# A change to a kernel

A Trainium2 kernel in Tile for eight cores. Each change is traced through the code before it is run; then its result is given, and at the end why.

## The inputs

From the reference program:

~~~python
kernel_name = 'mk_flamingo_gated_d2_seqx_r8_54fc59'
~~~

The reference program's inputs, by name, type and shape, before any split over the cores:

~~~text
x: bfloat16 [8, 128, 256]
fside_S2_0: bfloat16 [128]
ctx_2048: bfloat16 [8, 128, 256]
mask_Bx1x2048_fk1: bfloat16 [8, 1, 256]
g_xattn: bfloat16 [2]
g_ffn: bfloat16 [2]
L0_xattn_k: bfloat16 [16, 256]
L0_ffn_kernel: bfloat16 [256, 256]
L0_ffn_bias: bfloat16 [256]
L1_xattn_Wq: bfloat16 [128, 128]
L1_xattn_bq: bfloat16 [128]
L1_xattn_Wk: bfloat16 [128, 128]
L1_xattn_bk: bfloat16 [128]
L1_xattn_Wv: bfloat16 [128, 128]
L1_xattn_bv: bfloat16 [128]
L1_ffn_gate_w: bfloat16 [8, 256]
L1_ffn_w_gate: bfloat16 [8, 256, 176]
L1_ffn_w_up: bfloat16 [8, 256, 176]
L1_ffn_w_down: bfloat16 [8, 176, 256]
L1_ffn_sw_gate: bfloat16 [256, 704]
L1_ffn_sw_up: bfloat16 [256, 704]
L1_ffn_sw_down: bfloat16 [704, 256]
L1_ffn_shared_gate_w: bfloat16 [256, 1]
~~~

## The kernel

This version passes the check below.

~~~python
import numpy as np
import ml_dtypes
import concourse.bass as bass
from concourse import mybir
BF = mybir.dt.bfloat16
F16 = mybir.dt.float16
F32 = mybir.dt.float32
I8 = mybir.dt.int8
ALU = mybir.AluOpType
ACT = mybir.ActivationFunctionType
AX = mybir.AxisListType
P = 128
D = 256
NH0, HD0 = 16, 8
NH1 = 16
NE, FI, FS = 8, 176, 704
OFF = 1536.0
EPS = 1e-5
def input_shard_spec():
    b = ("core_a", "core_b", "hbm")
    return {
        "x": (b, None, None),
        "ctx_2048": (b, None, None),
        "mask_Bx1x2048_fk1": (b, None, None),
    }
def _const_table():
    c = {}
    p = np.arange(P)
    c["exp"] = (p[:, None] % 32 == np.arange(256)[None, :] // 8).astype(float)
    c["tri"] = (p[:, None] + p[None, :] >= 127).astype(float)
    c["ex2"] = (p[:, None] % 16 == np.arange(P)[None, :] // 8).astype(float)
    c["m16"] = (p[:, None] // 16 == np.arange(8)[None, :]).astype(float)
    z = np.zeros((P, 240))
    for hh in range(2):
        for i in range(8):
            for j in range(8):
                z[hh * 64 + i * 8 + j, 112 + hh * 8 + j] = 1.0
    c["sel"] = z
    c["blk"] = (p[:, None] // 8 == p[None, :] // 8).astype(float)
    c["hm"] = ((p[:, None] // 8) % 4 == np.arange(4)[None, :]).astype(float)
    c["ones"] = np.ones((P, P))
    c["zero"] = np.zeros((P, P))
    off, o, cols = {}, 0, []
    for k, v in c.items():
        off[k] = (o, v.shape[1])
        o += v.shape[1]
        cols.append(v)
    return np.concatenate(cols, 1).astype(ml_dtypes.bfloat16), off
def kernel(tc, ins, outs):
    nc = tc.nc
    table, off = _const_table()
    cdram = nc.inline_tensor(table)
    with tc.sbuf_pool(name="work", bufs=1) as wp:
        def st(shape, dt, name, **kw):
            return wp.tile(shape, dt, name=name, **kw)
        every = st([P, 8, D], BF, "every")
        mine = st([P, D], BF, "mine")
        with tc.manual_schedule():
            _body(tc, nc, ins, st, off, cdram, mine)
        ov = outs[0][:, :, :].rearrange("r p f -> p r f")
        parts = [slice(n, n + 32) for n in range(0, P, 32)]
        with tc.collective(replica_groups=[list(range(8))], shared_outs=[every[:]], sems=len(parts)) as cc:
            for n, hf in enumerate(parts):
                cc.remote_dma_broadcast_einops(every[hf], mine[hf], remote_sem=cc.sems[n], repeat="R p f -> S p R f")
            for n, hf in enumerate(parts):
                cc.wait_inc(cc.sems[n], 16, acquire=[every[hf]])
        for hf in parts:
            nc.sync.dma_start(out=ov[hf], in_=every[hf])
def _body(tc, nc, ins, st, off, cdram, mine):
    V_, S_, G_, T_, SY = nc.vector, nc.scalar, nc.gpsimd, nc.tensor, nc.sync
    x_sb = st([P, D], BF, "x_sb")
    c_sb = st([P, D], BF, "c_sb")
    NC1 = off["sel"][0]
    cst = st([P, NC1], BF, "cst")
    cs2 = st([P, off["zero"][0] - NC1], BF, "cs2")
    T_sb = st([P, NH0, D], BF, "T_sb")
    skip = st([P, 1], BF, "skip")
    gts = st([P, 4], BF, "gts")
    kd = ins["L0_xattn_k"][:, :]
    kscr = nc.dram_tensor("kscr", [8, 384], BF)
    kern = st([P, 2, D], BF, "kern")
    b0 = st([P, D], BF, "b0")
    b0c = st([P, 2], BF, "b0c")
    wqkv = st([P, 3, P], BF, "wqkv")
    bqk = st([P, 2], BF, "bqk")
    bv = st([1, P], BF, "bv")
    ms16 = st([P, 2], BF, "ms16")
    mrow = st([1, D], BF, "mrow")
    gw = st([9, D], BF, "gw")
    wg = st([P, NE, 2, FI], BF, "wg")
    wu = st([P, NE, 2, FI], BF, "wu")
    sg = st([P, 2, FS], BF, "sg")
    su = st([P, 2, FS], BF, "su")
    wd = st([P, 11, D], BF, "wd")
    sd = st([P, 6, D], BF, "sd")
    gx, gf, bb, mk = ins["g_xattn"][:], ins["g_ffn"][:], ins["L0_ffn_bias"][:], ins["mask_Bx1x2048_fk1"][0, 0, :]
    def C(k):
        o, n = off[k]
        return cst[:, o : o + n] if o < NC1 else cs2[:, o - NC1 : o - NC1 + n]
    def load_T(h, src, base, step):
        SY.dma_start(out=T_sb[:, h : h + 4, :], in_=bass.AP(tensor=src.tensor, offset=base, ap=[[1, P], [step, 4], [1, D]]))
    SY.dma_start(out=x_sb[:], in_=ins["x"][0, :, :])
    S_.dma_start(out=c_sb[:], in_=ins["ctx_2048"][0, :, :])
    ks = kscr[:, :]
    SY.dma_start(out=b0[:], in_=bass.AP(tensor=bb.tensor, offset=0, ap=[[0, P], [1, D]]))
    load_T(4, kd, 4 * D - 127, D)
    SY.dma_start(out=cst[:], in_=cdram[:, 0:NC1])
    load_T(8, kd, 8 * D - 127, D)
    SY.dma_start(
        out=bass.AP(tensor=ks.tensor, offset=P, ap=[[4 * 384, 2], [384, 4], [1, D]]),
        in_=bass.AP(tensor=kd.tensor, offset=0, ap=[[12 * D, 2], [D, 4], [1, D]]))
    SY.dma_start(out=kscr[:, 0:P], in_=cdram[0:8, off["zero"][0] : off["zero"][0] + P])
    SY.dma_start(out=kern[:], in_=ins["L0_ffn_kernel"][:, :].rearrange("(c p) f -> p c f", p=P))
    SY.dma_start(out=cs2[:], in_=cdram[:, NC1 : off["zero"][0]])
    SY.dma_start(out=b0c[:], in_=bass.AP(tensor=bb.tensor, offset=0, ap=[[1, P], [P, 2]]))
    load_T(12, ks, 4 * 384 + 1, 384)
    load_T(0, ks, 1, 384)
    for n, k in enumerate(["L1_xattn_Wq", "L1_xattn_Wk", "L1_xattn_Wv"]):
        SY.dma_start(out=wqkv[:, n, :], in_=ins[k][:, :])
    SY.dma_start(out=bqk[:, 0:1], in_=ins["L1_xattn_bq"][:].rearrange("(p o) -> p o", o=1))
    SY.dma_start(out=bqk[:, 1:2], in_=ins["L1_xattn_bk"][:].rearrange("(p o) -> p o", o=1))
    SY.dma_start(out=ms16[:], in_=bass.AP(tensor=mk.tensor, offset=mk.offset, ap=[[1, P], [P, 2]]))
    SY.dma_start(out=bv[:], in_=ins["L1_xattn_bv"][:].rearrange("(o p) -> o p", o=1))
    SY.dma_start(out=gw[0:8, :], in_=ins["L1_ffn_gate_w"][:, :])
    SY.dma_start(out=gw[8:9, :], in_=ins["L1_ffn_shared_gate_w"][:, :].rearrange("d o -> o d"))
    SY.dma_start(out=mrow[:], in_=ins["mask_Bx1x2048_fk1"][0, :, :])
    for w, k in ((wg, "L1_ffn_w_gate"), (wu, "L1_ffn_w_up")):
        SY.dma_start(out=w[:].rearrange("p e c i -> p e (c i)"), in_=ins[k][:, :, :].rearrange("e (p c) i -> p e (c i)", c=2))
    SY.dma_start(out=sg[:], in_=ins["L1_ffn_sw_gate"][:, :].rearrange("(p c) i -> p c i", c=2))
    SY.dma_start(out=su[:], in_=ins["L1_ffn_sw_up"][:, :].rearrange("(p c) i -> p c i", c=2))
    SY.dma_start(out=sd[:, 0:5, :], in_=ins["L1_ffn_sw_down"][0 : 5 * P, :].rearrange("(c p) h -> p c h", p=P))
    SY.dma_start(out=sd[64:P, 5, :], in_=ins["L1_ffn_sw_down"][5 * P : FS, :])
    SY.dma_start(
        out=wd[:], in_=ins["L1_ffn_w_down"][:, :, :].rearrange("e i h -> (e i) h").rearrange("(c p) h -> p c h", p=P)
    )
    nhalf = st([P, 1], F32, "nhalf")
    V_.memset(nhalf[:], -0.5)
    warm = st([P, 1], F32, "warm")
    S_.preload_act_table_set("natural_log_exp_and_others")
    eps = st([P, 1], F32, "eps")
    V_.memset(eps[:], EPS)
    ident = st([P, P], BF, "ident")
    identf = st([P, P], F32, "identf")
    zz = st([P, 2 * D], BF, "zz")
    V_.memset(zz[:], 0.0)
    G_.memset(ident[:], 1.0)
    G_.affine_select(
        out=ident[:], in_=ident[:], pattern=[[-1, P]], compare_op=ALU.is_equal, fill=0.0, base=0, channel_multiplier=1)
    G_.dma_start(out=skip[:], in_=ins["fside_S2_0"][:].rearrange("(p o) -> p o", o=1))
    G_.dma_start(out=gts[:, 0:2], in_=bass.AP(tensor=gx.tensor, offset=0, ap=[[0, P], [1, 2]]))
    G_.dma_start(out=gts[:, 2:4], in_=bass.AP(tensor=gf.tensor, offset=0, ap=[[0, P], [1, 2]]))
    V_.tensor_copy(out=identf[:], in_=ident[:])
    ident = ident[:]
    dcol = st([1, 8, 10], BF, "dcol")
    V_.memset(dcol[:], 0.0)
    V_.memset(dcol[:, :, 8:9], 1.0)
    magic = st([P, 1], F32, "magic")
    V_.memset(magic[:], 1.0)
    row = st([1, 3, P], F16, "row")
    V_.memset(row[:, 0, :], 1.0)
    V_.memset(row[:, 1:3, :], -OFF)
    def chunks(ap):
        return ap.rearrange("p (c m) -> p c m", c=2)
    def pow_rstd(var, rs, scale, nm):
        ve = st([P, 1], F32, "ve" + nm)
        G_.tensor_scalar(out=ve[:], in0=var, scalar1=scale, scalar2=EPS, op0=ALU.mult, op1=ALU.add)
        G_.tensor_tensor(out=rs[:], in0=ve[:], in1=nhalf[:], op=ALU.pow)
    def act_rstd(ss, rs):
        S_.activation(out=rs[:], in_=ss[:], func=ACT.Ln, scale=1.0 / D, bias=eps[:])
        S_.activation(out=rs[:], in_=rs[:], func=ACT.Exp, scale=-0.5)
    with (
        tc.psum_pool(name="ps_t", bufs=1) as ps_t,
        tc.psum_pool(name="ps_y", bufs=2) as ps_y,
        tc.psum_pool(name="ps_w", bufs=2) as ps_w,
    ):
        spare = ps_t.tile([P, 2 * D], F32, name="spare", tag="d")
        def busy(n):
            for _ in range(n):
                T_.matmul(spare[:], zz[:, 0:P], zz[:], start=True, stop=True)
        busy(6)
        s6 = st([P, 6], F32, "s6")
        mv = st([P, 2], F32, "mv")
        V_.bn_stats(out=s6[:], in_=x_sb[:])
        V_.bn_aggr(out=mv[:], in_=s6[:])
        v = st([P, 2, P], F32, "v")
        V_.tensor_scalar(out=v[:], in0=chunks(x_sb[:])[:, :, ::-1], scalar1=mv[:, 0:1], scalar2=None, op0=ALU.subtract)
        am = st([P, 4], F32, "am")
        ami = st([P, 4], F32, "ami")
        V_.tensor_reduce(out=am[:, 2:3], in_=b0[:], axis=AX.X, op=ALU.max, apply_absolute_value=True)
        V_.tensor_scalar(out=am[:, 2:3], in0=am[:, 2:3], scalar1=1.0 / 127.0, scalar2=1e-35, op0=ALU.mult, op1=ALU.max)
        V_.reciprocal(out=ami[:, 2:3], in_=am[:, 2:3])
        r0 = st([P, 1], F32, "r0")
        sr = st([P, 1], F32, "sr")
        pow_rstd(mv[:, 1:2], r0, 1.0, "0")
        vc = st([P, 2, P], F32, "vc")
        vx = st([P, 2, P], F16, "vx")
        G_.tensor_tensor(out=vc[:], in0=v[:][:, :, ::-1], in1=chunks(c_sb[:]), op=ALU.mult)
        G_.tensor_tensor(out=sr[:], in0=skip[:], in1=r0[:], op=ALU.mult)
        G_.tensor_scalar(out=vx[:], in0=vc[:], scalar1=0.0, scalar2=sr[:], op0=ALU.add, op1=ALU.mult)
        gt = st([P, 4], F32, "gt")
        cT_ps = ps_t.tile([P, 2, P], BF, name="cT_ps", tag="a")
        cT = st([P, 2, P], BF, "cT")
        cr = st([P, 2, P], BF, "cr")
        S_.copy(out=cr[:], in_=chunks(c_sb[:])[:, :, ::-1])
        for c in range(2):
            T_.transpose(cT_ps[:, c, :], cr[:, c, :], ident)
        S_.copy(out=cT[:], in_=cT_ps[:])
        vT_ps = ps_t.tile([P, 2, P], F32, name="vT_ps", tag="b")
        for c in range(2):
            T_.transpose(vT_ps[:, c, :], v[:, c, :], identf[:])
        vT2 = spare[:, 0:D].rearrange("p (c a d) -> p c a d", c=2, a=4)
        for c in range(2):
            T_.transpose(spare[:, c * P : (c + 1) * P], v[:, c, :], identf[:])
        vTs = st([P, 2, 64], F32, "vTs")
        vTv = vTs[:].rearrange("p c (a d) -> p c a d", a=2)
        ex2 = st([P, P], F32, "ex2")
        rm = st([P, 8], F32, "rm")
        rx = st([P, 8], F32, "rx")
        S_.copy(out=ex2[:], in_=C("ex2"))
        S_.copy(out=vTv, in_=vT2[:, :, 0::3, :])
        x1r = st([P, 8, D], F32, "x1r")
        xps = {}
        def expand(t2):
            xps[t2] = xp = ps_w.tile([P, 2, D], F32, name="xp", tag="w")
            for n in range(2):
                eo = off["exp"][0] + n * P
                T_.matmul(xp[:, n, :], cst[16 * t2 : 16 * t2 + 32, eo : eo + P], c_sb[16 * t2 : 16 * t2 + 32, :], start=True, stop=True)
        def evac(t2):
            for n in range(2):
                S_.activation(out=x1r[:, t2 + n, :], in_=xps[t2][:, n, :], func=ACT.Copy, scale=rx[:, t2 + n : t2 + n + 1])
        expand(2)
        kv = st([P, 2, NH0, 8, 8], F16, "kv")
        def mkkv(eng, vT, h0, o, cc=(0, 1)):
            for c in cc:
                eng.tensor_tensor(
                    out=kv[:, c, h0 : h0 + 4, :, :],
                    in0=vT[:, c, o : o + 32].rearrange("p (h i) -> p h i", i=8).unsqueeze(3).to_broadcast([P, 4, 8, 8]),
                    in1=cT[:, c, h0 * 8 : h0 * 8 + 32].rearrange("p (h j) -> p h j", j=8).unsqueeze(2).to_broadcast([P, 4, 8, 8]),
                    op=ALU.mult)
        mkkv(V_, vT_ps, 4, 32, (0,))
        V_.tensor_scalar(out=rm[:], in0=C("m16"), scalar1=r0[:], scalar2=None, op0=ALU.mult)
        mkkv(V_, vT_ps, 4, 32, (1,))
        rx_ps = ps_t.tile([P, 8], F32, name="rx_ps", tag="a")
        T_.matmul(rx_ps[:], ex2[:], rm[:], start=True, stop=True)
        S_.copy(out=rx[:], in_=rx_ps[:])
        evac(2)
        S_.activation(out=gt[:], in_=gts[:], func=ACT.Exp, scale=2.0)
        Tt = st([P, 8, P], BF, "Tt")
        tri = C("tri").unsqueeze(1).to_broadcast([P, 4, P])
        V_.tensor_tensor(out=Tt[:, 0:4, :], in0=T_sb[:, 4:8, 0:P], in1=tri, op=ALU.mult)
        G_.tensor_tensor(out=Tt[:, 4:8, :], in0=T_sb[:, 8:12, 0:P], in1=tri, op=ALU.mult)
        mkkv(V_, vT_ps, 8, 64)
        mkkv(G_, vTs, 12, 32)
        mkkv(G_, vTs, 0, 0)
        yx = st([P, 8, D], F16, "yx")
        def conv(t, y_ps, n):
            for hh in range(2):
                h = 2 * t + hh
                o = y_ps[hh * 64 : hh * 64 + 64, n, :]
                l0 = kv[:, 0, h, :, :].rearrange("p i j -> p (i j)")
                l1 = kv[:, 1, h, :, :].rearrange("p i j -> p (i j)")
                if 4 <= h < 12:
                    tr = Tt[:, h - 4, :]
                    T_.matmul(o[:, 0:P], l0, tr, start=True, stop=False, skip_group_check=True)
                    T_.matmul(o[:, P:D], l0, T_sb[:, h, P:D], start=False, stop=False, skip_group_check=True)
                else:
                    tr = T_sb[:, h, 0:P]
                    T_.matmul(o, l0, T_sb[:, h, :], start=True, stop=False, skip_group_check=True)
                T_.matmul(o[:, P:D], l1, tr, start=False, stop=True, skip_group_check=True)
        def gate(t, y_ps, n):
            V_.tensor_tensor(out=yx[:, t, :], in0=y_ps[:, n, :], in1=x1r[:, t, :], op=ALU.mult)
        acc = ps_t.tile([P, D], F32, name="acc", tag="c")
        def gather(t, first=False, last=False):
            so = off["sel"][0] - NC1
            T_.matmul(acc[:], cs2[:, so + 112 - 16 * t : so + 240 - 16 * t], yx[:, t, :], start=first, stop=last)
        def y_tile():
            return ps_y.tile([P, 2, D], F32, name="y_ps")
        expand(4)
        evac(4)
        S_.activation(out=gt[:], in_=gt[:], func=ACT.Ln, bias=magic[:])
        ya = y_tile()
        conv(2, ya, 0)
        conv(3, ya, 1)
        S_ps = ps_t.tile([P, D], F32, name="S_ps", tag="b")
        T_.matmul(S_ps[:], C("blk"), vx[:].rearrange("p c m -> p (c m)"), start=True, stop=True)
        kT = ps_t.tile([P, 2, D], BF, name="kT", tag="a")
        for f in range(2):
            for c in range(2):
                T_.transpose(kT[:, f, c * P : (c + 1) * P], kern[:, c, f * P : (f + 1) * P], ident)
        yb = y_tile()
        conv(4, yb, 0)
        conv(5, yb, 1)
        expand(6)
        lnb = st([P, 1], F32, "lnb")
        S_.activation(out=lnb[:], in_=am[:, 2:3], func=ACT.Ln)
        evac(6)
        S_.activation(out=gt[:], in_=gt[:], func=ACT.Exp, scale=-1.0)
        z = st([P, D], F16, "z")
        gate(2, ya, 0)
        gate(3, ya, 1)
        V_.tensor_tensor(out=z[:], in0=S_ps[:], in1=c_sb[:], op=ALU.mult)
        gate(4, yb, 0)
        gate(5, yb, 1)
        expand(0)
        evac(0)
        S_.activation(out=gt[:], in_=gt[:], func=ACT.Identity, scale=-2.0, bias=magic[:])
        gather(2, first=True)
        T_.matmul(acc[:], ident, z[:], start=False, stop=False)
        ya = y_tile()
        conv(6, ya, 0)
        conv(7, ya, 1)
        gather(3)
        V_.tensor_reduce(out=am[:, 0:2], in_=kT[:], axis=AX.X, op=ALU.max, apply_absolute_value=True)
        V_.tensor_scalar(out=am[:, 0:2], in0=am[:, 0:2], scalar1=1.0 / 127.0, scalar2=1e-35, op0=ALU.mult, op1=ALU.max)
        V_.reciprocal(out=ami[:, 0:2], in_=am[:, 0:2])
        gate(6, ya, 0)
        gate(7, ya, 1)
        yb = y_tile()
        conv(0, yb, 0)
        conv(1, yb, 1)
        gather(4)
        gather(5)
        gather(6)
        gather(7)
        gate(0, yb, 0)
        gate(1, yb, 1)
        gather(0)
        gather(1, last=True)
        x1 = st([P, D], F32, "x1")
        sm1 = st([P, 1], F32, "sm1")
        nm1 = st([P, 1], F32, "nm1")
        xc = st([P, D + 1], F32, "xc")
        G_.memset(xc[:, D : D + 1], 1e-35)
        qt = st([P, 2, D], I8, "qt")
        for f in range(2):
            S_.activation(out=qt[:, f, :], in_=kT[:, f, :], func=ACT.Copy, scale=ami[:, f : f + 1])
        V_.scalar_tensor_tensor(out=x1[:], in0=acc[:], scalar=gt[:, 0:1], in1=x_sb[:], op0=ALU.mult, op1=ALU.add, accum_out=sm1[:])
        V_.tensor_scalar(out=nm1[:], in0=sm1[:], scalar1=-1.0 / D, scalar2=None, op0=ALU.mult)
        qb = st([P, 2], I8, "qb")
        qbi = st([P, 2], BF, "qbi")
        G_.tensor_scalar(out=qb[:], in0=b0c[:], scalar1=ami[:, 2:3], scalar2=-127.0, op0=ALU.mult, op1=ALU.max)
        G_.tensor_copy(out=qbi[:], in_=qb[:])
        kq = st([P, 2, D], F16, "kq")
        for f in range(2):
            G_.tensor_scalar(out=kq[:, f, :], in0=qt[:, f, :], scalar1=am[:, f : f + 1], scalar2=0.0, op0=ALU.mult, op1=ALU.add)
        wT_ps = ps_w.tile([P, 3, P], BF, name="wT_ps", tag="w")
        for n in range(3):
            T_.transpose(wT_ps[:, n, :], wqkv[:, n, :], ident)
        busy(2)
        wT = st([P, 3, P], BF, "wT")
        S_.copy(out=wT[:], in_=wT_ps[:])
        k_ps = ps_w.tile([P, D], F32, name="k_ps", tag="w")
        T_.matmul(k_ps[:], wT[:, 1, :], c_sb[:], start=True, stop=True)
        busy(2)
        rs1 = st([P, 1], F32, "rs1")
        vs1 = st([P, 1], F32, "vs1")
        sq = st([P, D], F32, "sq")
        S_.activation(out=sq[:], in_=x1[:], func=ACT.Square, bias=nm1[:], accum_out=vs1[:])
        sd1 = st([P, 1], F32, "sd1")
        S_.activation(out=sd1[:], in_=vs1[:], func=ACT.Ln, scale=1.0 / D, bias=eps[:])
        sb1 = st([P, 1], F32, "sb1")
        S_.activation(out=sb1[:], in_=sd1[:], func=ACT.Exp, scale=0.5, bias=lnb[:])
        S_.activation(out=rs1[:], in_=sd1[:], func=ACT.Exp, scale=-0.5)
        xcc = st([P, D], F32, "xcc")
        V_.tensor_scalar(out=xc[:, 0:D], in0=x1[:], scalar1=nm1[:], scalar2=1.0 / 127.0, op0=ALU.add, op1=ALU.mult)
        G_.tensor_scalar(out=xcc[:], in0=x1[:], scalar1=nm1[:], scalar2=1.0, op0=ALU.add, op1=ALU.mult)
        a0 = st([P, 4], F32, "a0")
        V_.tensor_reduce(out=a0[:, 0:1], in_=xc[:], axis=AX.X, op=ALU.max, apply_absolute_value=True)
        V_.reciprocal(out=a0[:, 1:2], in_=a0[:, 0:1])
        hl = st([P, 2], BF, "hl")
        iv = st([P, 1], F32, "iv")
        G_.tensor_tensor(out=iv[:], in0=sb1[:], in1=a0[:, 1:2], op=ALU.mult)
        G_.tensor_copy(out=hl[:, 0:1], in_=iv[:])
        G_.tensor_tensor(out=hl[:, 1:2], in0=iv[:], in1=hl[:, 0:1], op=ALU.subtract)
        G_.tensor_scalar(out=a0[:, 2:3], in0=a0[:, 0:1], scalar1=rs1[:], scalar2=gt[:, 2:3], op0=ALU.mult, op1=ALU.mult)
        b0_ps = ps_w.tile([2, D], F32, name="b0_ps", tag="w")
        for c in range(2):
            T_.matmul(b0_ps[:, c * P : (c + 1) * P], qbi[:, c : c + 1].to_broadcast([P, 2]), ident, start=True, stop=True)
        b0r = st([2, D], BF, "b0r")
        S_.copy(out=b0r[:], in_=b0_ps[:])
        kqp = ps_t.tile([P, 2, D], F32, name="kqp", tag="a")
        for f in range(2):
            for c in range(2):
                T_.matmul(kqp[:, c, f * P : (f + 1) * P], kq[:, f, c * P : (c + 1) * P], ident, start=True, stop=True)
        kqd = st([P, 2, D], F16, "kqd")
        S_.copy(out=kqd[:], in_=kqp[:])
        q0 = st([P, D], F16, "q0")
        V_.tensor_scalar(out=q0[:], in0=xcc[:], scalar1=a0[:, 1:2], scalar2=OFF, op0=ALU.mult, op1=ALU.add)
        qT_ps = ps_t.tile([P, 2, P], F32, name="qT_ps", tag="b")
        qT = st([P, 2, P], BF, "qT")
        T_.matmul(qT_ps[:], row[:, 0, :], row[:, 1:3, :], start=True, stop=False, skip_group_check=True)
        busy(2)
        for c in range(2):
            T_.matmul(qT_ps[:, c, :], q0[:, c * P : (c + 1) * P], ident, start=False, stop=True, skip_group_check=True)
        ivr = st([2, P], BF, "ivr")
        T_.matmul(spare[0:2, 0:P], hl[:], ident, start=True, stop=True)
        S_.copy(out=ivr[:], in_=spare[0:2, 0:P])
        V_.tensor_scalar(out=qT[:], in0=qT_ps[:], scalar1=127.0, scalar2=-127.0, op0=ALU.min, op1=ALU.max)
        y2 = ps_t.tile([P, D], F32, name="y2", tag="c")
        for c in range(2):
            T_.matmul(y2[:], qT[:, c, :], kqd[:, c, :], start=(c == 0), stop=False)
        T_.matmul(y2[:], ivr[:], b0r[:], start=False, stop=True)
        yb16 = st([P, D], BF, "yb16")
        yq = st([P, D], I8, "yq")
        e0 = st([P, 3], F32, "e0")
        V_.tensor_scalar(out=yb16[:], in0=y2[:], scalar1=1.0 / 127.0, scalar2=1e-35, op0=ALU.mult, op1=ALU.max, accum_out=e0[:, 0:1])
        V_.reciprocal(out=e0[:, 1:2], in_=e0[:, 0:1])
        bqkf = st([P, 2], F32, "bqkf")
        hmf = st([P, 2, 4], F32, "hmf")
        ms = st([P, 2], F32, "ms")
        tmr = st([1, D], BF, "tmr")
        negm = st([1, D], BF, "negm")
        V = st([P, 2, NH1, 10], F16, "V")
        G_.tensor_copy(out=ms[:], in_=ms16[:])
        G_.tensor_copy(out=bqkf[:], in_=bqk[:])
        G_.tensor_copy(out=hmf[:, 0, :], in_=C("hm"))
        G_.tensor_scalar(out=hmf[:, 1, :], in0=hmf[:, 0, :], scalar1=bqkf[:, 1:2], scalar2=None, op0=ALU.mult)
        G_.tensor_tensor(out=e0[:, 2:3], in0=e0[:, 0:1], in1=a0[:, 2:3], op=ALU.mult)
        V_.tensor_scalar(out=yq[:], in0=y2[:], scalar1=e0[:, 1:2], scalar2=0.0, op0=ALU.mult, op1=ALU.max)
        x2 = st([P, D], F32, "x2")
        s62 = st([P, 6], F32, "s62")
        mv2 = st([P, 2], F32, "mv2")
        nm2 = mv2[:, 0:1]
        V_.scalar_tensor_tensor(out=x2[:], in0=yq[:], scalar=e0[:, 2:3], in1=x1[:], op0=ALU.mult, op1=ALU.add)
        V_.bn_stats(out=s62[:], in_=x2[:])
        V_.bn_aggr(out=mv2[:], in_=s62[:])
        ones = C("ones")
        v_ps = ps_w.tile([P, 2, P], F32, name="v_ps", tag="w")
        for c in range(2):
            T_.matmul(v_ps[:, c, :], c_sb[:, c * P : (c + 1) * P], wT[:, 2, :], start=True, stop=False)
            T_.matmul(v_ps[:, c, :], ones[0:1, :], bv[:], start=False, stop=True)
        km = st([P, 4, D], F16, "km")
        for j in range(4):
            S_.activation(out=km[:, j, :], in_=k_ps[:], func=ACT.Identity, scale=hmf[:, 0, j : j + 1], bias=hmf[:, 1, j : j + 1])
        for c in range(2):
            S_.activation(
                out=V[:, c, :, 0:8], in_=v_ps[:, c, :].rearrange("p (h d) -> p h d", d=8), func=ACT.Copy, scale=ms[:, c : c + 1])
            G_.tensor_copy(out=V[:, c, :, 8:9], in_=ms[:, c : c + 1].unsqueeze(2).to_broadcast([P, NH1, 1]))
        busy(8)
        gT_ps = ps_w.tile([P, 2, 10], BF, name="gT_ps", tag="w")
        for c in range(2):
            T_.transpose(gT_ps[:, c, 0:9], gw[:, c::2], ident[0:9, 0:9])
        busy(3)
        n2 = st([P, D], F16, "n2")
        rs2 = st([P, 1], F32, "rs2")
        wqr = st([P, P], F16, "wqr")
        gwT = st([P, 2, 9], BF, "gwT")
        S_.activation(out=rs2[:], in_=mv2[:, 1:2], func=ACT.Ln, bias=eps[:])
        S_.activation(out=rs2[:], in_=rs2[:], func=ACT.Exp, scale=-0.5)
        V_.tensor_scalar(out=n2[:], in0=x2[:], scalar1=nm2, scalar2=None, op0=ALU.subtract)
        S_.copy(out=gwT[:], in_=gT_ps[:, :, 0:9])
        G_.tensor_scalar(out=tmr[:], in0=mrow[:], scalar1=-1e38, scalar2=1e38, op0=ALU.mult, op1=ALU.add)
        G_.tensor_scalar(out=tmr[:], in0=tmr[:], scalar1=1.0, scalar2=1e-30, op0=ALU.mult, op1=ALU.add)
        G_.tensor_scalar(out=negm[:], in0=mrow[:], scalar1=-1.0, scalar2=1e6 * np.sqrt(8.0), op0=ALU.add, op1=ALU.mult)
        V_.tensor_scalar(out=wqr[:], in0=wT[:, 0, :], scalar1=rs2[:], scalar2=None, op0=ALU.mult)
        q_ps = [ps_t.tile([P, P], F32, name="q_ps" + g, tag=g) for g in "bc"]
        q = st([P, D], F16, "q")
        for t in range(2):
            T_.matmul(q_ps[t][:], wqr[:], n2[:, t * P : (t + 1) * P], start=True, stop=True)
        V_.tensor_scalar(out=q[:, 0:P], in0=q_ps[0][:], scalar1=bqkf[:, 0:1], scalar2=None, op0=ALU.add)
        S_.activation(out=q[:, P:D], in_=q_ps[1][:], func=ACT.Identity, bias=bqkf[:, 0:1])
        busy(2)
    isq = 1.0 / np.sqrt(8.0)
    with (
        tc.psum_pool(name="ps_s", bufs=3, reuse_waits="tile") as ps_s,
        tc.psum_pool(name="ps_o", bufs=1, reuse_waits="tile") as ps_o,
        tc.sbuf_pool(name="pp", bufs=3) as pp,
    ):
        o_ps = [ps_o.tile([P, 2 * D], F32, name=f"o_ps{g}") for g in range(2)]
        ov = [o[:, 0:160].rearrange("p (t h e) -> p t h e", t=2, h=8) for o in o_ps]
        on = st([P, 2, NH1, 8], F16, "on")
        den = st([P, 2, NH1], F32, "den")
        NG = 8
        sps, pes = {}, {}
        def init(banks=(0, 1)):
            for g in banks:
                T_.matmul(o_ps[g][:], zz[:, 0:P], zz[:], start=True, stop=False, skip_group_check=True)
                for t in range(2):
                    T_.matmul(
                        ov[g][:, t, :, :], tmr[:, t * P : (t + 1) * P], dcol[:], start=False, stop=False, skip_group_check=True)
        def scores(k):
            j, gg = k // 2, k % 2
            s_ps = sps[k] = ps_s.tile([P, 2, 2, D], F32, name="s_ps")
            for c in range(2):
                for g2 in range(2):
                    r = 32 * (2 * gg + g2)
                    T_.matmul(s_ps[:, g2, c, :], km[r : r + 32, j, c * P : (c + 1) * P], q[r : r + 32, :], start=True, stop=True)
        def expo(k):
            pe = pes[k] = pp.tile([P, 2, 2, D], BF, name="pe")
            S_.activation(out=pe[:], in_=sps[k][:], func=ACT.Exp, scale=isq)
        def pv(k):
            j, gg = k // 2, k % 2
            for g2 in range(2):
                h = 4 * (2 * gg + g2) + j
                for t in range(2):
                    for c in range(2):
                        T_.matmul(
                            ov[gg][:, t, 4 * g2 + j, 0:9], pes[k][:, g2, c, t * P : (t + 1) * P], V[:, c, h, 0:9],
                            start=False, stop=(c == 1), skip_group_check=True)
        def norm(g, sl):
            n = len(range(*sl.indices(8)))
            hd = slice(8 * g + sl.start, 8 * g + sl.stop, sl.step)
            V_.reciprocal(out=den[:, :, hd], in_=ov[g][:, :, sl, 8:9].rearrange("p t h o -> p t (h o)"))
            V_.tensor_tensor(
                out=on[:, :, hd, :], in0=ov[g][:, :, sl, 0:8], in1=den[:, :, hd].unsqueeze(3).to_broadcast([P, 2, n, 8]), op=ALU.mult)
        def hs(k):
            return k % 2, slice(k // 2, k // 2 + 5, 4)
        qa = st([P, 2], F32, "qa")
        qk = st([P, 1], BF, "qk")
        bd = st([1, 1], F32, "bd")
        flag = st([1, 1], mybir.dt.int32, "flag")
        V_.tensor_reduce(out=qa[:, 0:1], in_=q[:], axis=AX.X, op=ALU.max, apply_absolute_value=True)
        V_.tensor_reduce(out=qa[:, 1:2], in_=km[:].rearrange("p j s -> p (j s)"), axis=AX.X, op=ALU.max, apply_absolute_value=True)
        V_.tensor_tensor(out=qk[:], in0=qa[:, 0:1], in1=qa[:, 1:2], op=ALU.mult)
        cen = st([P, 3 * P], F16, "cen")
        V_.memset(cen[:], -1.0 / D)
        V_.tensor_tensor(out=cen[:, P : 2 * P], in0=cen[:, P : 2 * P], in1=ident, op=ALU.add)
        x2c = st([P, D], F32, "x2c")
        V_.tensor_scalar(out=x2c[:], in0=x2[:], scalar1=nm2, scalar2=None, op0=ALU.subtract)
        for k in range(3):
            scores(k)
        init()
        T_.matmul(o_ps[1][0:1, D : D + P], qk[:], C("blk"), start=False, stop=True, skip_group_check=True)
        V_.tensor_reduce(out=bd[:], in_=o_ps[1][0:1, D : D + P], axis=AX.X, op=ALU.max)
        V_.tensor_scalar(out=flag[:], in0=bd[:], scalar1=60.0 / isq, scalar2=None, op0=ALU.is_le)
        E = mybir.EngineType
        for k in range(NG - 1):
            expo(k)
            if k == 4:
                ok = nc.values_load(flag[0:1, 0:1], engines=[E.PE, E.DVE, E.Activation, E.Pool, E.SP], min_val=0, max_val=1)
            pv(k)
            if k + 3 < NG:
                scores(k + 3)
            norm(*hs(k))
        expo(NG - 1)
        with tc.If(ok < 1, preferred_fallthrough_block=False):
            init()
            qm = st([P, 4, D], F16, "qm")
            V_.memset(qm[:], 0.0)
            for a in range(4):
                V_.tensor_copy(out=qm[32 * a : 32 * a + 32, a, :], in_=q[32 * a : 32 * a + 32, :])
            with tc.For_i(0, 4) as j:
                for a in range(4):
                    s_ps = ps_s.tile([P, 2, 2, D], F32, name="s_ps")
                    mx = st([P, 2], F32, "mx", bufs=2)
                    pr = st([P, 2, D], BF, "pr", bufs=2)
                    pT = pes[NG - 1][:, a - 2, :, :] if a >= 2 else st([P, 2, D], BF, "pT", bufs=2)[:]
                    for t in range(2):
                        T_.matmul(s_ps[:, 0, t, :], qm[:, a, t * P : (t + 1) * P], km[:, bass.ds(j, 1), :], start=True, stop=False)
                        T_.matmul(s_ps[:, 0, t, :], ones[0:1, :], negm[:], start=False, stop=True)
                    V_.tensor_reduce(out=mx[:], in_=s_ps[:, 0, :, :], axis=AX.X, op=ALU.max)
                    V_.tensor_scalar(out=mx[:], in0=mx[:], scalar1=-isq, scalar2=None, op0=ALU.mult)
                    for t in range(2):
                        S_.activation(out=pr[:, t, :], in_=s_ps[:, 0, t, :], func=ACT.Exp, scale=isq, bias=mx[:, t : t + 1])
                    for t in range(2):
                        for c in range(2):
                            T_.matmul(s_ps[:, 1, t, c * P : (c + 1) * P], pr[:, t, c * P : (c + 1) * P], ident, start=True, stop=True)
                    for c in range(2):
                        V_.tensor_copy(
                            out=pT[:, c, :].rearrange("p (t m) -> p t m", t=2), in_=s_ps[:, 1, :, c * P : (c + 1) * P])
                    for t in range(2):
                        for c in range(2):
                            T_.matmul(
                                ov[a // 2][:, t, bass.ds(j + 4 * (a % 2), 1), 0:9], pT[:, c, t * P : (t + 1) * P], V[:, c, bass.ds(j + 4 * a, 1), 0:9],
                                start=False, stop=(c == 1), skip_group_check=True)
            for g in range(2):
                norm(g, slice(0, 8, 1))
            init((1,))
        pv(NG - 1)
        norm(*hs(NG - 1))
        for _ in range(2):
            T_.matmul(o_ps[0][:, D : 2 * D], zz[:, 0:P], zz[:, 0:D], start=False, stop=True, skip_group_check=True)
        S_.activation(out=warm[:], in_=nhalf[:], func=ACT.Silu)
        xq = ps_s.tile([P, 2, 2, D], F32, name="s_ps")
        xo = ps_s.tile([P, 2, 2, D], F32, name="s_ps")
        ont = [on[:, t, :, :].rearrange("p h d -> p (h d)") for t in range(2)]
        for t in range(2):
            T_.matmul(xq[:, 0, 0, :], ont[t], cen[:, (1 - t) * P : (3 - t) * P], start=(t == 0), stop=(t == 1))
        for t in range(2):
            T_.matmul(xo[:, 0, 0, t * P : (t + 1) * P], ont[t], ident, start=True, stop=True)
        n3 = st([P, D], F16, "n3")
        x3 = st([P, D], F32, "x3")
        V_.scalar_tensor_tensor(out=n3[:], in0=xq[:, 0, 0, :], scalar=gt[:, 1:2], in1=x2c[:], op0=ALU.mult, op1=ALU.add)
        V_.scalar_tensor_tensor(out=x3[:], in0=xo[:, 0, 0, :], scalar=gt[:, 1:2], in1=x2[:], op0=ALU.mult, op1=ALU.add)
    with (
        tc.psum_pool(name="ps_f", bufs=1, reuse_waits="tile") as ps_f,
        tc.psum_pool(name="ps_g", bufs=2, reuse_waits="tile") as ps_g,
        tc.psum_pool(name="ps_u", bufs=3, reuse_waits="tile") as ps_u,
    ):
        vs3 = st([P, 1], F32, "vs3")
        rs = st([P, 3], F32, "rs3")
        S_.activation(out=sq[:], in_=n3[:], func=ACT.Square, accum_out=vs3[:])
        ve3 = st([P, 1], F32, "ve3")
        G_.tensor_scalar(out=ve3[:], in0=vs3[:], scalar1=1.0 / D, scalar2=EPS, op0=ALU.mult, op1=ALU.add)
        G_.tensor_tensor(out=rs[:, 0:1], in0=ve3[:], in1=nhalf[:], op=ALU.pow)
        fb = ps_f.tile([P, 2 * D], F32, name="fb")
        f_ps, r_ps = fb[:, 0:D], fb[:, 0:9]
        spare = ps_f.tile([P, 2 * D], F32, name="spare", tag="t", bufs=2)
        def busy(n):
            for _ in range(n):
                T_.matmul(spare[:], zz[:, 0:P], zz[:], start=True, stop=True)
        busy(2)
        nT_ps = fb[:, D : 2 * D].rearrange("p (c m) -> p c m", c=2)
        for c in range(2):
            T_.matmul(nT_ps[:, c, :], n3[:, c::2], ident, start=True, stop=True)
        nT = st([P, 2, P], F16, "nT")
        V_.tensor_copy(out=nT[:], in_=nT_ps)
        busy(1)
        for c in range(2):
            T_.matmul(r_ps, nT[:, c, :], gwT[:, c, :], start=(c == 0), stop=(c == 1))
        m8 = st([P, 8], F32, "m8")
        nb = st([P, 1], F32, "nb")
        th = st([P, 9], F32, "th")
        cw = st([P, 9], F32, "cw")
        comb = st([P, 9], F32, "comb")
        V_.tensor_scalar(out=rs[:, 1:2], in0=rs[:, 0:1], scalar1=-0.5, scalar2=None, op0=ALU.mult)
        V_.max(out=m8[:], in_=r_ps[:, 0:8])
        V_.tensor_scalar(out=nb[:], in0=m8[:, 0:1], scalar1=m8[:, 1:2], scalar2=rs[:, 1:2], op0=ALU.add, op1=ALU.mult)
        n3n = st([P, D], F16, "n3n")
        nTn = st([P, 2, P], F16, "nTn")
        V_.tensor_scalar(out=n3n[:], in0=n3[:], scalar1=rs[:, 0:1], scalar2=None, op0=ALU.mult)
        h = st([P, 4, 352], BF, "h")
        hT = st([P, 17, P], BF, "hT")
        gps = {}
        cs0 = [0, P, 2 * P, 3 * P, 4 * P, FS - P]
        def gu(n, what="gu"):
            todo = []
            if "g" in what:
                gps[n, 0] = ps_g.tile([P, 384], F32, name="g_ps")
                todo.append((gps[n, 0], wg, sg))
            if "u" in what:
                gps[n, 2] = ps_u.tile([P, 384], F32, name="u_ps")
                todo.append((gps[n, 2], wu, su))
            for ps, wr, ws in todo:
                if n < 4:
                    for c in range(2):
                        T_.matmul(
                            ps[:, 0:352].rearrange("p (e i) -> p e i", e=2), nT[:, c, :], wr[:, 2 * n : 2 * n + 2, c, :], start=(c == 0), stop=(c == 1))
                else:
                    for i in range(3):
                        o = cs0[3 * (n - 4) + i]
                        for c in range(2):
                            T_.matmul(ps[:, i * P : (i + 1) * P], ws[:, c, o : o + P], nTn[:, c, :], start=(c == 0), stop=(c == 1))
        def silu(n):
            sl = gps[n, 1] = st([P, 384], BF, "sl", bufs=3)
            if n < 4:
                S_.activation(out=sl[:, 0:352], in_=gps[n, 0][:, 0:352], func=ACT.Silu, scale=rs[:, 0:1])
            else:
                S_.activation(out=sl[:], in_=gps[n, 0][:], func=ACT.Silu)
        def hmul(n):
            if n < 4:
                for e in range(2):
                    a, b = 176 * e, 176 * e + 176
                    V_.scalar_tensor_tensor(
                        out=h[:, n, a:b], in0=gps[n, 2][:, a:b], scalar=comb[:, 2 * n + e : 2 * n + e + 1], in1=gps[n, 1][:, a:b],
                        op0=ALU.mult, op1=ALU.mult)
            else:
                o = 11 + 3 * (n - 4)
                V_.tensor_tensor(
                    out=hT[:, o : o + 3, :].rearrange("p k m -> p (k m)"), in0=gps[n, 2][:], in1=gps[n, 1][:], op=ALU.mult)
        ends = [0, 2, 5, 8, 11]
        hf = h[:].rearrange("p n i -> p (n i)")
        tps = {}
        def flip(n):
            t_ps = tps[n] = ps_f.tile([P, 3, P], BF, name="t_ps", tag="t", bufs=2)
            for i in range(ends[n], ends[n + 1]):
                T_.transpose(t_ps[:, i - ends[n], :], hf[:, i * P : (i + 1) * P], ident)
        def fcopy(n, eng):
            lo, hi = ends[n], ends[n + 1]
            eng(out=hT[:, lo:hi, :], in_=tps[n][:, 0 : hi - lo, :])
        def down(n):
            for i in range(ends[n], ends[n + 1]):
                T_.matmul(f_ps, hT[:, i, :], wd[:, i, :], start=(i == 0), stop=(i == 10))
        def sdown(out, n):
            for i in range(3 * n, 3 * n + 3):
                r = slice(64, P) if i == 5 else slice(0, P)
                T_.matmul(out, hT[r, 11 + i, :], sd[r, i, :], start=(i == 0), stop=(i == 5))
        SC, VC = S_.copy, V_.tensor_copy
        gu(0)
        gu(1)
        for c in range(2):
            T_.matmul(spare[:, c * P : (c + 1) * P], n3n[:, c::2], ident, start=True, stop=True)
        S_.activation(out=th[:, 0:8], in_=r_ps[:, 0:8], func=ACT.Tanh, scale=rs[:, 0:1], bias=nb[:])
        silu(0)
        silu(1)
        S_.copy(out=nTn[:], in_=spare[:, 0:D].rearrange("p (c m) -> p c m", c=2))
        V_.tensor_scalar(out=cw[:, 0:8], in0=th[:, 0:8], scalar1=1.0, scalar2=rs[:, 1:2], op0=ALU.add, op1=ALU.mult)
        V_.scalar_tensor_tensor(out=comb[:, 0:8], in0=r_ps[:, 0:8], scalar=m8[:, 1:2], in1=cw[:, 0:8], op0=ALU.is_ge, op1=ALU.mult)
        hmul(0)
        gu(2)
        gu(3, "g")
        flip(0)
        silu(2)
        S_.activation(out=th[:, 8:9], in_=r_ps[:, 8:9], func=ACT.Tanh, scale=rs[:, 1:2])
        fcopy(0, SC)
        hmul(1)
        gu(3, "u")
        flip(1)
        down(0)
        silu(3)
        fcopy(1, SC)
        hmul(2)
        gu(4)
        flip(2)
        down(1)
        silu(4)
        fcopy(2, SC)
        hmul(3)
        gu(5)
        flip(3)
        down(2)
        hmul(4)
        silu(5)
        fcopy(3, SC)
        V_.tensor_scalar(out=cw[:, 8:9], in0=th[:, 8:9], scalar1=-0.5, scalar2=0.5, op0=ALU.mult, op1=ALU.add)
        ng = st([P, 1], F32, "ng")
        V_.tensor_scalar(out=ng[:], in0=gt[:, 3:4], scalar1=-1.0, scalar2=None, op0=ALU.mult)
        V_.tensor_tensor(out=comb[:, 8:9], in0=cw[:, 8:9], in1=gt[:, 3:4], op=ALU.mult)
        s_ps = ps_f.tile([P, D], F32, name="sh_ps", tag="t", bufs=2)
        sdown(s_ps[:], 0)
        down(3)
        hmul(5)
        V_.scalar_tensor_tensor(out=x3[:], in0=f_ps, scalar=ng[:], in1=x3[:], op0=ALU.mult, op1=ALU.add)
        sdown(s_ps[:], 1)
        V_.scalar_tensor_tensor(out=mine[:], in0=s_ps[:], scalar=comb[:, 8:9], in1=x3[:], op0=ALU.mult, op1=ALU.add)
~~~

## The check

Each version is built for the chip and then run in the instruction-level simulator with its race detector on. The run must end, and the outputs must be finite and agree with the reference within bounds. A version can fail by a data race, a semaphore race, a deadlock, NaN or inf, wrong values, a read of memory that it has not written, or a refusal by the build. The simulator fills memory that was never written with NaN and refuses most reads of bytes that still belong to an earlier tile. Tile gives a tile its slot at its first write; tiles of one tag take their slots in the order in which the code first writes them, while other ready work may be reordered; a deadlock over slots is found when the kernel is built.

## Change 1, to the kernel above

~~~diff
--- before.py
+++ after.py
@@ -346,12 +346,20 @@
         wT_ps = ps_w.tile([P, 3, P], BF, name="wT_ps", tag="w")
         for n in range(3):
             T_.transpose(wT_ps[:, n, :], wqkv[:, n, :], ident)
-        busy(2)
         wT = st([P, 3, P], BF, "wT")
         S_.copy(out=wT[:], in_=wT_ps[:])
+        kqp = ps_t.tile([P, 2, D], F32, name="kqp", tag="a")
+        for f in range(2):
+            for c in range(2):
+                T_.matmul(kqp[:, c, f * P : (f + 1) * P], kq[:, f, c * P : (c + 1) * P], ident, start=True, stop=True)
+        qT_ps = ps_t.tile([P, 2, P], F32, name="qT_ps", tag="b")
+        T_.matmul(qT_ps[:], row[:, 0, :], row[:, 1:3, :], start=True, stop=False, skip_group_check=True)
         k_ps = ps_w.tile([P, D], F32, name="k_ps", tag="w")
         T_.matmul(k_ps[:], wT[:, 1, :], c_sb[:], start=True, stop=True)
-        busy(2)
+        b0_ps = ps_w.tile([2, D], F32, name="b0_ps", tag="w")
+        for c in range(2):
+            T_.matmul(b0_ps[:, c * P : (c + 1) * P], qbi[:, c : c + 1].to_broadcast([P, 2]), ident, start=True, stop=True)
+        busy(3)
         rs1 = st([P, 1], F32, "rs1")
         vs1 = st([P, 1], F32, "vs1")
         sq = st([P, D], F32, "sq")
@@ -373,23 +381,13 @@
         G_.tensor_copy(out=hl[:, 0:1], in_=iv[:])
         G_.tensor_tensor(out=hl[:, 1:2], in0=iv[:], in1=hl[:, 0:1], op=ALU.subtract)
         G_.tensor_scalar(out=a0[:, 2:3], in0=a0[:, 0:1], scalar1=rs1[:], scalar2=gt[:, 2:3], op0=ALU.mult, op1=ALU.mult)
-        b0_ps = ps_w.tile([2, D], F32, name="b0_ps", tag="w")
-        for c in range(2):
-            T_.matmul(b0_ps[:, c * P : (c + 1) * P], qbi[:, c : c + 1].to_broadcast([P, 2]), ident, start=True, stop=True)
+        kqd = st([P, 2, D], F16, "kqd")
+        S_.copy(out=kqd[:], in_=kqp[:])
         b0r = st([2, D], BF, "b0r")
         S_.copy(out=b0r[:], in_=b0_ps[:])
-        kqp = ps_t.tile([P, 2, D], F32, name="kqp", tag="a")
-        for f in range(2):
-            for c in range(2):
-                T_.matmul(kqp[:, c, f * P : (f + 1) * P], kq[:, f, c * P : (c + 1) * P], ident, start=True, stop=True)
-        kqd = st([P, 2, D], F16, "kqd")
-        S_.copy(out=kqd[:], in_=kqp[:])
         q0 = st([P, D], F16, "q0")
         V_.tensor_scalar(out=q0[:], in0=xcc[:], scalar1=a0[:, 1:2], scalar2=OFF, op0=ALU.mult, op1=ALU.add)
-        qT_ps = ps_t.tile([P, 2, P], F32, name="qT_ps", tag="b")
         qT = st([P, 2, P], BF, "qT")
-        T_.matmul(qT_ps[:], row[:, 0, :], row[:, 1:3, :], start=True, stop=False, skip_group_check=True)
-        busy(2)
         for c in range(2):
             T_.matmul(qT_ps[:, c, :], q0[:, c * P : (c + 1) * P], ident, start=False, stop=True, skip_group_check=True)
         ivr = st([2, P], BF, "ivr")
@@ -436,19 +434,18 @@
             S_.activation(
                 out=V[:, c, :, 0:8], in_=v_ps[:, c, :].rearrange("p (h d) -> p h d", d=8), func=ACT.Copy, scale=ms[:, c : c + 1])
             G_.tensor_copy(out=V[:, c, :, 8:9], in_=ms[:, c : c + 1].unsqueeze(2).to_broadcast([P, NH1, 1]))
-        busy(8)
-        gT_ps = ps_w.tile([P, 2, 10], BF, name="gT_ps", tag="w")
+        gT_ps = ps_t.tile([P, 2, 10], BF, name="gT_ps", tag="a")
         for c in range(2):
             T_.transpose(gT_ps[:, c, 0:9], gw[:, c::2], ident[0:9, 0:9])
-        busy(3)
+        gwT = st([P, 2, 9], BF, "gwT")
+        S_.copy(out=gwT[:], in_=gT_ps[:, :, 0:9])
+        busy(5)
         n2 = st([P, D], F16, "n2")
         rs2 = st([P, 1], F32, "rs2")
         wqr = st([P, P], F16, "wqr")
-        gwT = st([P, 2, 9], BF, "gwT")
         S_.activation(out=rs2[:], in_=mv2[:, 1:2], func=ACT.Ln, bias=eps[:])
         S_.activation(out=rs2[:], in_=rs2[:], func=ACT.Exp, scale=-0.5)
         V_.tensor_scalar(out=n2[:], in0=x2[:], scalar1=nm2, scalar2=None, op0=ALU.subtract)
-        S_.copy(out=gwT[:], in_=gT_ps[:, :, 0:9])
         G_.tensor_scalar(out=tmr[:], in0=mrow[:], scalar1=-1e38, scalar2=1e38, op0=ALU.mult, op1=ALU.add)
         G_.tensor_scalar(out=tmr[:], in0=tmr[:], scalar1=1.0, scalar2=1e-30, op0=ALU.mult, op1=ALU.add)
         G_.tensor_scalar(out=negm[:], in0=mrow[:], scalar1=-1.0, scalar2=1e6 * np.sqrt(8.0), op0=ALU.add, op1=ALU.mult)
@@ -459,7 +456,6 @@
             T_.matmul(q_ps[t][:], wqr[:], n2[:, t * P : (t + 1) * P], start=True, stop=True)
         V_.tensor_scalar(out=q[:, 0:P], in0=q_ps[0][:], scalar1=bqkf[:, 0:1], scalar2=None, op0=ALU.add)
         S_.activation(out=q[:, P:D], in_=q_ps[1][:], func=ACT.Identity, bias=bqkf[:, 0:1])
-        busy(2)
     isq = 1.0 / np.sqrt(8.0)
     with (
         tc.psum_pool(name="ps_s", bufs=3, reuse_waits="tile") as ps_s,
~~~

### Trace

1. Hunks in order.
 - Hunk 1: `busy(2)` before and after `k_ps` goes. `kqp` (tag "a"), `qT_ps` with its row matmul (tag "b") and `b0_ps` (tag "w") move up beside `k_ps`; `busy(3)` follows.
 - Hunk 2: the old copies of those blocks go, the `kqd` copy moves ahead of `b0r`, and a `busy(2)` goes.
 - Hunk 3: `busy(8)` and `busy(3)` become one `busy(5)`; `gT_ps` moves from `ps_w` tag "w" to `ps_t` tag "a"; the `gwT` copy moves ahead of `rs2`.
 - Hunk 4: the last `busy(2)` goes.

2. Operands of the early `kqp`. It reads `kq[:, f, ...]`, written by the two `G_.tensor_scalar(out=kq[:, f, :], ...)` lines just above `wT_ps`. These need `qt` (Scalar, above) and `am` (Vector, earlier). Both columns of f and both of c are looped, so all 512 fp32 columns are written before `S_.copy(out=kqd[:], in_=kqp[:])`. That is 2 KiB, one bank.

3. Does tag "a" cycle? Its one slot goes `cT_ps`, `rx_ps`, `kT`, `kqp`, `gT_ps`. `kT`'s last readers are the `am` reduce and the two `qt` activations, both written before `kqp`. `kq` itself depends on `qt`. No engine reaches those readers through a later TensorE instruction: `qt` needs `ami`, which Vector finishes before the last gates. The slot is freed independently of `kqp`.

4. Row matmul into `qT_ps`. Tag "b" goes `vT_ps`, `S_ps`, `qT_ps`, `q_ps` b. `S_ps` is last read by `V_.tensor_tensor(out=z[:], ...)`, far above. `row` is memset near the top. The 256 output columns take 1 KiB of one bank.

5. Could the accumulation be spoilt between the row matmul and the two `start=False` matmuls? TensorE now runs `k_ps`, `b0_ps` and `busy(3)` in between. The Trainium skill states that first_mm clears bits only in the output's own 2 KiB bank. These tiles sit in "w" and "d", and PSUM tiles pad to a bank, so bits in "b" stay set and -OFF is added as before.

6. Tag "w", two slots: the last `xp` tiles, then `wT_ps`, `k_ps`, `b0_ps`, `v_ps`. That order is unchanged; only the trailing `gT_ps` leaves. `b0_ps` needs a slot while `k_ps` stays live until `km`. `S_.copy(out=wT[:], in_=wT_ps[:])` precedes it and depends only on the three transposes, so the `wT_ps` slot frees. Its operand `qbi` is written by GpSimd before `kq`.

7. `v_ps` then takes either the `b0_ps` slot, freed by `S_.copy(out=b0r[:], ...)`, or the `k_ps` slot, freed by the four `km` activations. Could the second case lock? `km` needs `hmf` and `k_ps`, not `v_ps`; the activations that read `v_ps` come after `km` on Scalar. No cycle on either choice.

8. Scalar order after the move: `Square`, `sd1`, `sb1`, `rs1`, `kqd`, `b0r`, `ivr`. `kqd` waits for `kqp`, already issued on TensorE before `k_ps`. Neither copy needs `q0`, and y2 reads `kqd` and `b0r` only afterwards.

9. `gT_ps` in tag "a": `kqp`'s sole reader is `kqd`, earlier. Each transpose of [9,128] writes nine bf16 columns at byte offset 0 or 20. The odd ninth zeroes half-word 9 of its own group; `gT_ps[:, :, 0:9]` skips it, and offset 20 is word aligned. `gwT` is allocated just before its copy and read in the last section.

10. Does the early `gwT` copy stall Scalar behind something circular? It waits for transposes standing behind `v_ps` on TensorE. `v_ps` waits at most for `km`, earlier on Scalar. `busy(5)` and the q matmuls that need `rs2` come after the transposes. Closed.

11. Removed busy blocks: each writes only `spare`. `spare[0:2, 0:P]` is written by the `hl` matmul before `ivr` reads it, so no data came from the dummies. At the pool change the old banks pass to `ps_s` and `ps_o`; `scores(0)` needs `q` and `km`, and `q[:, P:D]` is on Scalar after the `gwT` copy. With the Trainium skill's strict FIFO on Scalar, the bank "a" reader lies ahead of that write.

12. Weighing: no fault found. Riskiest is `gT_ps` taking the single slot of `kqp`; `S_.copy(out=kqd[:], in_=kqp[:])`, issued well before it, closes that. The forecast is a pass.

Verdict before the run: it passes the check (chance of passing: 92 in 100).

### Result

The version passed the check.

## Why change 1 passed

A near version deadlocked:

~~~text
concourse.bass_interp.DeadlockException: Deadlock detected!
Tile b0_ps_404 (needed by I-405, InstMatmult from kernel.py::382) is waiting for a slot of tag 'w' of pool 'ps_w' (bufs=2); all of that tag's slots are held by k_ps_377, wT_ps_369.
If the tiles on a line above must be live at the same time, raise bufs= for their tag or give some of them another tag.
Core 0, ins I-406, InstMatmult from kernel.py::382 deadlocked waiting for instruction I-405, InstMatmult from kernel.py::382 to start in instruction I-406
Core 0, ins I-408, InstTensorCopy from kernel.py::384 deadlocked waiting for instruction I-405, InstMatmult from kernel.py::382 to complete in instruction I-408
[cut]
~~~

From that version to this one:

~~~diff
--- before.py
+++ after.py
@@ -344,17 +344,21 @@
         for f in range(2):
             G_.tensor_scalar(out=kq[:, f, :], in0=qt[:, f, :], scalar1=am[:, f : f + 1], scalar2=0.0, op0=ALU.mult, op1=ALU.add)
-        wg_ps = ps_w.tile([P, 3 * P + 20], BF, name="wT_ps", tag="w")
-        wT_ps = wg_ps[:, 0 : 3 * P].rearrange("p (n m) -> p n m", n=3)
-        gT_ps = wg_ps[:, 3 * P : 3 * P + 20].rearrange("p (c e) -> p c e", c=2)
+        wT_ps = ps_w.tile([P, 3, P], BF, name="wT_ps", tag="w")
         for n in range(3):
             T_.transpose(wT_ps[:, n, :], wqkv[:, n, :], ident)
-        busy(2)
         wT = st([P, 3, P], BF, "wT")
-        S_.copy(out=wT[:], in_=wT_ps)
+        S_.copy(out=wT[:], in_=wT_ps[:])
+        kqp = ps_t.tile([P, 2, D], F32, name="kqp", tag="a")
+        for f in range(2):
+            for c in range(2):
+                T_.matmul(kqp[:, c, f * P : (f + 1) * P], kq[:, f, c * P : (c + 1) * P], ident, start=True, stop=True)
+        qT_ps = ps_t.tile([P, 2, P], F32, name="qT_ps", tag="b")
+        T_.matmul(qT_ps[:], row[:, 0, :], row[:, 1:3, :], start=True, stop=False, skip_group_check=True)
         k_ps = ps_w.tile([P, D], F32, name="k_ps", tag="w")
         T_.matmul(k_ps[:], wT[:, 1, :], c_sb[:], start=True, stop=True)
-        for c in range(2):
-            T_.transpose(gT_ps[:, c, 0:9], gw[:, c::2], ident[0:9, 0:9])
-        busy(2)
+        b0_ps = ps_w.tile([2, D], F32, name="b0_ps", tag="w")
+        for c in range(2):
+            T_.matmul(b0_ps[:, c * P : (c + 1) * P], qbi[:, c : c + 1].to_broadcast([P, 2]), ident, start=True, stop=True)
+        busy(3)
         rs1 = st([P, 1], F32, "rs1")
         vs1 = st([P, 1], F32, "vs1")
@@ -378,22 +382,11 @@
         G_.tensor_tensor(out=hl[:, 1:2], in0=iv[:], in1=hl[:, 0:1], op=ALU.subtract)
         G_.tensor_scalar(out=a0[:, 2:3], in0=a0[:, 0:1], scalar1=rs1[:], scalar2=gt[:, 2:3], op0=ALU.mult, op1=ALU.mult)
-        b0_ps = ps_w.tile([2, D], F32, name="b0_ps", tag="w")
-        for c in range(2):
-            T_.matmul(b0_ps[:, c * P : (c + 1) * P], qbi[:, c : c + 1].to_broadcast([P, 2]), ident, start=True, stop=True)
+        kqd = st([P, 2, D], F16, "kqd")
+        S_.copy(out=kqd[:], in_=kqp[:])
         b0r = st([2, D], BF, "b0r")
         S_.copy(out=b0r[:], in_=b0_ps[:])
-        kqp = ps_t.tile([P, 2, D], F32, name="kqp", tag="a")
-        for f in range(2):
-            for c in range(2):
-                T_.matmul(kqp[:, c, f * P : (f + 1) * P], kq[:, f, c * P : (c + 1) * P], ident, start=True, stop=True)
-        gwT = st([P, 2, 9], BF, "gwT")
-        S_.copy(out=gwT[:], in_=gT_ps[:, :, 0:9])
-        kqd = st([P, 2, D], F16, "kqd")
-        S_.copy(out=kqd[:], in_=kqp[:])
         q0 = st([P, D], F16, "q0")
         V_.tensor_scalar(out=q0[:], in0=xcc[:], scalar1=a0[:, 1:2], scalar2=OFF, op0=ALU.mult, op1=ALU.add)
-        qT_ps = ps_t.tile([P, 2, P], F32, name="qT_ps", tag="b")
         qT = st([P, 2, P], BF, "qT")
-        T_.matmul(qT_ps[:], row[:, 0, :], row[:, 1:3, :], start=True, stop=False, skip_group_check=True)
         for c in range(2):
             T_.matmul(qT_ps[:, c, :], q0[:, c * P : (c + 1) * P], ident, start=False, stop=True, skip_group_check=True)
@@ -442,7 +435,10 @@
                 out=V[:, c, :, 0:8], in_=v_ps[:, c, :].rearrange("p (h d) -> p h d", d=8), func=ACT.Copy, scale=ms[:, c : c + 1])
             G_.tensor_copy(out=V[:, c, :, 8:9], in_=ms[:, c : c + 1].unsqueeze(2).to_broadcast([P, NH1, 1]))
-        busy(8)
-        for _ in range(2):
-            T_.matmul(spare[:, 0:D], zz[:, 0:P], zz[:, 0:D], start=True, stop=True)
+        gT_ps = ps_t.tile([P, 2, 10], BF, name="gT_ps", tag="a")
+        for c in range(2):
+            T_.transpose(gT_ps[:, c, 0:9], gw[:, c::2], ident[0:9, 0:9])
+        gwT = st([P, 2, 9], BF, "gwT")
+        S_.copy(out=gwT[:], in_=gT_ps[:, :, 0:9])
+        busy(5)
         n2 = st([P, D], F16, "n2")
         rs2 = st([P, 1], F32, "rs2")
~~~

The place most easily broken is tag "w" of `ps_w` (bufs=2) at `b0_ps`, the next tile after `wT_ps` and `k_ps`. `k_ps` is held until the `km` activations, much later, so `b0_ps` must take the slot of `wT_ps`. Here the sole reader of that tile is `S_.copy(out=wT[:], in_=wT_ps[:])`. It comes before the `b0r` copy on Scalar and needs only the three transposes, so the slot frees.

In the near version the tile named `wT_ps` also held `gT_ps`, and its last reader was `S_.copy(out=gwT[:], in_=gT_ps[:, :, 0:9])`, written after `S_.copy(out=b0r[:], in_=b0_ps[:])`. The message says that `b0_ps_404` waits while `k_ps_377` and `wT_ps_369` hold the slots, and that I-408 waits for I-405. I-408 comes from line 384, two lines below the `b0_ps` matmul of line 382, which is where the `b0r` copy stands in that version. The cycle: `b0_ps` needs the `gwT` copy, that copy stands behind the `b0r` copy, and the `b0r` copy needs `b0_ps`.

The passing version gives `gT_ps` its own tile in tag "a", whose previous holder `kqp` is released by the earlier `kqd` copy. The rule that a tile waits for a slot still held comes from the message; that ScalarE keeps the written order here comes from `with tc.manual_schedule():` around `_body`. The near version never became a program, so nothing reached a chip.

The trace in hindsight. The forecast was right. Step 6 decided it: two slots, four tiles, and the `wT_ps` slot freed by the `wT` copy ahead of `b0_ps`. Steps 3, 9 and 10 close the other half, tag "a" for `gT_ps` and the early `gwT` copy. The recount agrees: `kqp` fills 2048 bytes, `qT_ps` 1024, tag "a" holds five tiles in turn, and the second `gT_ps` group starts at byte 20. Step 12 ranks `gT_ps` in tag "a" as riskiest, whereas the near failure sat in tag "w", which step 6 had closed. Step 11 rests in part on bank placement at the pool change, which no line prints. The pass settles the slot doubts of steps 3, 6, 7 and 10 for the build.

To carry over. Under `tc.manual_schedule()`, when PSUM tiles of a tag with few slots are moved or merged, find the last use of each tile whose slot the next one needs, and check that this use does not stand, on its engine, behind an instruction that needs the waiting tile.
